# A change to a kernel

A Trainium2 kernel in Tile. Each change is traced through the code before it is run; then its result is given, and at the end why.

## The reference

~~~python
import numpy as np
import jax
import jax.numpy as jnp
def _softmax(x, axis=-1):
    return jax.nn.softmax(x, axis=axis)
def _gelu(x):
    return jax.nn.gelu(x, approximate=True)
def _silu(x):
    return jax.nn.silu(x)
def _sigmoid(x):
    return jax.nn.sigmoid(x)
def _layernorm(x, axis=-1, eps=1e-05):
    m = jnp.mean(x, axis=axis, keepdims=True)
    v = jnp.var(x, axis=axis, keepdims=True)
    return (x - m) / jnp.sqrt(v + eps)
def _scatter_add(tgt, idx, src, axis=0):
    return tgt.at[idx].add(src)
def _segment_sum(src, seg, n):
    return jax.ops.segment_sum(src, seg, n)
kernel_name = 'mk_gnn_resnorm_d1_gnn_r8_2c994b'
def setup_inputs(seed: int=0):
    np.random.seed(seed)
    _w = jnp.asarray
    def _rec_inputs():
        import jax
        import jax.numpy as jnp
        _gk = jax.random.key(seed)
        x = -0.0005121 + 1.001 * jax.random.normal(jax.random.fold_in(_gk, 1), (6250, 64), jnp.float32)
        _s = jax.random.randint(jax.random.fold_in(_gk, 2), (100000,), 0, 6250, jnp.int32)
        _d = jax.random.randint(jax.random.fold_in(_gk, 3), (100000,), 0, 6250, jnp.int32)
        _loop = jnp.arange(6250, dtype=jnp.int32)
        src = jnp.concatenate([_s, _d, _loop])
        dst = jnp.concatenate([_d, _s, _loop])
        _o = jnp.argsort(dst, stable=True)
        src = src[_o]
        dst = dst[_o]
        edge_attr_64 = 0.000189758 + 1.00013 * jax.random.normal(jax.random.fold_in(_gk, 12), (206250, 64), jnp.float32)
        return (x, src, dst, edge_attr_64)
    x, src, dst, edge_attr_64 = _rec_inputs()
    def _L0_gnn_setup():
        import jax, jax.numpy as jnp
        import numpy as np
        N_NODES = 6250
        N_EDGES = 100000
        IN_NODE = 64
        IN_EDGE = 64
        HIDDEN = 128
        OUT_NODE = 64
        def _linear_params(key, fan_in, fan_out):
            k1, k2 = jax.random.split(key)
            bound = 1.0 / np.sqrt(fan_in)
            W = jax.random.uniform(k1, (fan_out, fan_in), jnp.float32, -bound, bound)
            b = jax.random.uniform(k2, (fan_out,), jnp.float32, -bound, bound)
            return (W, b)
        key = jax.random.key(seed)
        ks = jax.random.split(key, 10)
        src_node_features = jax.random.normal(ks[0], (N_NODES, IN_NODE), jnp.float32)
        edge_index = jax.random.randint(ks[1], (2, N_EDGES), 0, N_NODES, dtype=jnp.int32).astype(jnp.int64)
        edge_attr = jax.random.normal(ks[2], (N_EDGES, IN_EDGE), jnp.float32)
        u = jax.random.normal(ks[3], (1, 16), jnp.float32)
        batch = jnp.zeros((N_NODES,), jnp.int64)
        W1a, b1a = _linear_params(ks[4], IN_NODE + IN_EDGE, HIDDEN)
        W1b, b1b = _linear_params(ks[5], HIDDEN, OUT_NODE)
        W2a, b2a = _linear_params(ks[6], IN_NODE + OUT_NODE, HIDDEN)
        W2b, b2b = _linear_params(ks[7], HIDDEN, OUT_NODE)
        Wr, br = _linear_params(ks[8], OUT_NODE + IN_NODE, OUT_NODE)
        return {'src_node_features': src_node_features, 'edge_index': edge_index, 'edge_attr': edge_attr, 'u': u, 'batch': batch, 'W1a': W1a, 'b1a': b1a, 'W1b': W1b, 'b1b': b1b, 'W2a': W2a, 'b2a': b2a, 'W2b': W2b, 'b2b': b2b, 'Wr': Wr, 'br': br}
    _L0_gnn_all = _L0_gnn_setup()
    _L0_gnn_in = {k: v for k, v in _L0_gnn_all.items() if k in ('u', 'W1a', 'b1a', 'W1b', 'b1b', 'W2a', 'b2a', 'W2b', 'b2b', 'Wr', 'br')}
    del _L0_gnn_all
    return {'x': x, 'src': src, 'dst': dst, 'edge_attr_64': edge_attr_64, 'L0_gnn_u': _L0_gnn_in['u'], 'L0_gnn_W1a': _L0_gnn_in['W1a'], 'L0_gnn_b1a': _L0_gnn_in['b1a'], 'L0_gnn_W1b': _L0_gnn_in['W1b'], 'L0_gnn_b1b': _L0_gnn_in['b1b'], 'L0_gnn_W2a': _L0_gnn_in['W2a'], 'L0_gnn_b2a': _L0_gnn_in['b2a'], 'L0_gnn_W2b': _L0_gnn_in['W2b'], 'L0_gnn_b2b': _L0_gnn_in['b2b'], 'L0_gnn_Wr': _L0_gnn_in['Wr'], 'L0_gnn_br': _L0_gnn_in['br']}
def reference(x, src, dst, edge_attr_64, L0_gnn_u, L0_gnn_W1a, L0_gnn_b1a, L0_gnn_W1b, L0_gnn_b1b, L0_gnn_W2a, L0_gnn_b2a, L0_gnn_W2b, L0_gnn_b2b, L0_gnn_Wr, L0_gnn_br):
    import jax
    import jax.numpy as jnp
    def _L0_gnn_ref(src_node_features, edge_index, edge_attr, u, batch, W1a, b1a, W1b, b1b, W2a, b2a, W2b, b2b, Wr, br):
        import jax, jax.numpy as jnp
        import numpy as np
        N_NODES = 6250
        N_EDGES = 100000
        IN_NODE = 64
        IN_EDGE = 64
        HIDDEN = 128
        OUT_NODE = 64
        def _linear_params(key, fan_in, fan_out):
            k1, k2 = jax.random.split(key)
            bound = 1.0 / np.sqrt(fan_in)
            W = jax.random.uniform(k1, (fan_out, fan_in), jnp.float32, -bound, bound)
            b = jax.random.uniform(k2, (fan_out,), jnp.float32, -bound, bound)
            return (W, b)
        n_nodes = src_node_features.shape[0]
        row, col = (edge_index[0], edge_index[1])
        msg = jnp.concatenate([src_node_features[col], edge_attr], axis=1)
        h = jax.nn.relu(msg @ W1a.T + b1a)
        h = h @ W1b.T + b1b
        sums = jax.ops.segment_sum(h, row, num_segments=n_nodes)
        counts = jax.ops.segment_sum(jnp.ones((h.shape[0],), h.dtype), row, num_segments=n_nodes)
        agg = sums / jnp.maximum(counts, 1.0)[:, None]
        z = jnp.concatenate([src_node_features, agg], axis=1)
        z = jax.nn.relu(z @ W2a.T + b2a)
        z = z @ W2b.T + b2b
        out = jnp.concatenate([z, src_node_features], axis=1) @ Wr.T + br
        return out
    edge_index = jnp.stack([src, dst])
    batch0 = jnp.zeros((6250,), jnp.int32)
    x = _layernorm(x + _L0_gnn_ref(x, edge_index, edge_attr_64, L0_gnn_u, batch0, L0_gnn_W1a, L0_gnn_b1a, L0_gnn_W1b, L0_gnn_b1b, L0_gnn_W2a, L0_gnn_b2a, L0_gnn_W2b, L0_gnn_b2b, L0_gnn_Wr, L0_gnn_br), axis=-1)
    return x
_drawn_inputs = setup_inputs
def setup_inputs(seed=0):
    import zlib
    import numpy as np
    out = dict(_drawn_inputs(seed))
    spreads = {}
    factors = {'edge_attr_64': 8.0,
     'L0_gnn_W1a': 8.0,
     'L0_gnn_b1a': 30.821,
     'L0_gnn_W1b': 8.0,
     'L0_gnn_b1b': 58.172,
     'L0_gnn_b2a': 28.271,
     'L0_gnn_b2b': 11.011,
     'L0_gnn_br': 4.291}
    for name, (base, spread) in spreads.items():
        noise = np.random.default_rng([zlib.crc32(name.encode()), seed]).standard_normal(out[name].shape)
        drawn = base * np.exp(spread * noise) if base else spread * noise
        out[name] = jnp.asarray(drawn.astype(out[name].dtype))
    for name, factor in factors.items():
        out[name] = (out[name] * factor).astype(out[name].dtype)
    return out
~~~

## The kernel

This version passes the check below. Parts that the changes do not touch are left out, as marked.

~~~python
from contextlib import ExitStack
import concourse.bass as bass
import concourse.tile as tile
from concourse import mybir
from concourse._compat import with_exitstack
from concourse.masks import make_identity
F32 = mybir.dt.float32
BF16 = mybir.dt.bfloat16
I32 = mybir.dt.int32
U16 = mybir.dt.uint16
AF = mybir.ActivationFunctionType
ALU = mybir.AluOpType
# ... lines 13 to 39 left out
):
# ... lines 41 to 44 left out
    NT = E // P
# ... lines 46 to 69 left out
    before = const.tile([P, P], F32, name="before")
    nc.vector.tensor_scalar(before, diff_i, 0.0, None, op0=ALU.is_gt)
# ... lines 72 to 207 left out
    ):
# ... lines 209 to 232 left out
        def scatter(idx, data):
# ... lines 234 to 239 left out
            tc.declare_no_dep(s.ins, group="slots", reason="each slot is written once")
# ... lines 241 to 311 left out
                    nc.tensor.matmul(ps[:, r, :], oh[:, r, j, :], rt[:, r, j, : D + 1], start=True, stop=True)
                if was is None:
                    nc.vector.tensor_copy(acc[:, :, j, :], ps)
                else:
                    for r in range(RUNS):
                        t = r * RUN + t0 + j
                        nc.vector.scalar_tensor_tensor(
                            acc[:, r, j, :], was[:, r, :], keep[:, t : t + 1], ps[:, r, :],
                            op0=ALU.mult, op1=ALU.add,
                        )
                was = acc[:, :, j, :]
            nc.scalar.dma_start(sums_v[:, :, t0 : t0 + RED, :], acc)
        nc.vector.tensor_copy(ends_at, was)
    with (
        tc.tile_pool(name="node1", bufs=1) as n1,
        tc.tile_pool(name="nw", bufs=3) as nw,
        tc.tile_pool(name="nw_ps", bufs=2, space=PSUM) as nps,
    ):
        for b in range(NB):
            nc.gpsimd.indirect_dma_start(
                out=agg[:, b, :],
                out_offset=None,
                in_=sums,
                in_offset=bass.IndirectOffsetOnAxis(ap=lastidx[:, b : b + 1], axis=0),
            )
        for r in range(RUNS - 1):
            part = n1.tile([P, NB, D + 1], F32, name="part")
            nc.vector.tensor_tensor(
                part,
                ends_at[:, r : r + 1, :].to_broadcast([P, NB, D + 1]),
                cross[:, r, :, None].to_broadcast([P, NB, D + 1]),
                op=ALU.mult,
            )
            nc.vector.tensor_add(agg, agg, part)
        xb = n1.tile([P, NB, D], F32, name="xb")
        nc.vector.tensor_add(xb, zin[:, :, :D], br_t[:, None, :].to_broadcast([P, NB, D]))
        rc = n1.tile([P, NB], F32, name="rc")
        y = n1.tile([P, NB, D], F32, name="y")
        mv = n1.tile([P, NB, 2], F32, name="mv")
        for b0 in range(0, NB, SUB):
            n = min(SUB, NB - b0)
            bs = slice(b0, b0 + n)
            nc.vector.tensor_scalar(rc[:, bs], agg[:, bs, D], 1.0, None, op0=ALU.max)
            nc.vector.reciprocal(rc[:, bs], rc[:, bs])
            nc.vector.tensor_tensor(
                zin[:, bs, D:], agg[:, bs, :D], rc[:, bs, None].to_broadcast([P, n, D]), op=ALU.mult
            )
            tr = nps.tile([P, SUB * P], F32, name="ntr")
            for j in range(n):
                nc.tensor.transpose(tr[:, j * P : (j + 1) * P], zin[:, b0 + j, :], ident)
            zT = nw.tile([P, SUB * P], F32, name="zT")
            nc.vector.tensor_copy(zT[:, : n * P], tr[:, : n * P])
            p1 = nps.tile([P, SUB * P], F32, name="np1")
            nc.tensor.matmul(p1[:, : n * P], w2a_t, zT[:, : n * P], start=True, stop=True)
            z1 = nw.tile([P, SUB * P], F32, name="z1")
            nc.scalar.activation(z1[:, : n * P], p1[:, : n * P], AF.Relu, bias=b2a_t)
            p2 = nps.tile([D, SUB * P], F32, name="np2")
            nc.tensor.matmul(p2[:, : n * P], w2b_t, z1[:, : n * P], start=True, stop=True)
            z2 = nw.tile([D, SUB * P], F32, name="z2")
            nc.scalar.activation(z2[:, : n * P], p2[:, : n * P], AF.Identity, bias=b2b_t)
            p3 = nps.tile([P, SUB, D], F32, name="np3")
            for j in range(n):
                js = slice(j * P, (j + 1) * P)
                nc.tensor.matmul(p3[:, j, :], z2[:, js], wrz_t, start=True, stop=False)
                nc.tensor.matmul(p3[:, j, :], zT[:D, js], wrx_t, start=False, stop=True)
            nc.vector.tensor_add(y[:, bs, :], p3[:, :n, :], xb[:, bs, :])
            st = nw.tile([P, SUB, 6], F32, name="st")
            for j in range(n):
                nc.vector.bn_stats(st[:, j, :], y[:, b0 + j, :])
                nc.vector.bn_aggr(mv[:, b0 + j, :], st[:, j, :])
        rstd = n1.tile([P, NB], F32, name="rstd")
        nc.scalar.activation(rstd, mv[:, :, 1], AF.Sqrt, bias=eps)
        nc.vector.reciprocal(rstd, rstd)
        for b in range(NB):
            nc.vector.tensor_scalar(
                y[:, b, :], y[:, b, :], mv[:, b, 0:1], rstd[:, b : b + 1], op0=ALU.subtract, op1=ALU.mult
            )
        nc.sync.dma_start(out[: NF * P].rearrange("(b p) f -> p b f", p=P), y[:, :NF, :])
        nc.sync.dma_start(out[NF * P :], y[:REM, NF, :])
NG = 13
# ... lines 392 to 398 stand in the diff
BIG = 2.0**20
LATE = 4
BUFS = 3
RD = 6
# ... lines 403 to 409 stand in the diff
REST = 336
AT = (5, 12)
AHEAD, FREE, EACH = 2, 30, 42
FAR = -1000.0
def order_of(ngr):
    return [i * STEP % ngr for i in range(ngr)]
@with_exitstack
def fast_path(
    ctx: ExitStack,
    tc: tile.TileContext,
    flag: bass.AP,
    xT: bass.AP,
    srcT: bass.AP,
    dst: bass.AP,
    first: bass.AP,
    edgeT: bass.AP,
    w1b: bass.AP,
    w2b: bass.AP,
    w1aT: bass.AP,
    b1a: bass.AP,
    w1bT: bass.AP,
    b1b: bass.AP,
    w2aT: bass.AP,
    b2a: bass.AP,
    w2bT: bass.AP,
    b2b: bass.AP,
    wrT: bass.AP,
    br: bass.AP,
    out: bass.AP,
):
    nc = tc.nc
    D, N = xT.shape
    H = w1aT.shape[1]
    NT = srcT.shape[1]
    E = NT * P
    NB = N // P + 1
    NGR = NT // NG
    REM = N - (NB - 1) * P
    NE = len(EPOCHS)
    W = H + 2
    BLK = NG
    HALF = -(-NB // 2)
    T = BLK + 1
    order = order_of(NGR)
    assert NT % NG == 0 and NGR == sum(EPOCHS) and HEAD % BLK == 0 and sorted(order) == list(range(NGR))
    class Epoch:
        pass
    class Step:
        def __init__(self, epoch, at, lo, hi):
            self.epoch, self.at, self.lo, self.hi = epoch, at, lo, hi
    def by_bin(of_bin, of_rest):
        return [of_bin] * (NB - 1) + [of_rest]
    def edges_of(b, n):
        nodes = min(N, (b + 1) * P) - b * P
        mean = n * BLK * P * nodes * (1 / N - 1 / E)
        return nodes, mean, SPREAD * mean**0.5
    def low_of(b, n):
        _, mean, dev = edges_of(b, n)
        return max(0, int(mean - dev)) // P
    epochs, at_blk = [], 0
    for e, n in enumerate(EPOCHS):
        ep_ = Epoch()
        ep_.first, ep_.end = at_blk, at_blk + n
        at_blk += n
        taken = order[ep_.first : ep_.end]
        def top_of(b):
            nodes, mean, dev = edges_of(b, n)
            own = [
                min((g + 1) * N / NGR, b * P + nodes) - max(g * N / NGR, b * P)
                for g in taken
            ]
            own = sum(v for v in own if v > 0)
            rest = E % N if b == NB - 1 and NGR - 1 in taken else 0
            return -(-int(mean + own + rest + dev + 2 * SPREAD) // P)
        ep_.cap = by_bin(max(top_of(b) for b in range(NB - 1)), top_of(NB - 1))
        ep_.low = by_bin(low_of(0, n), low_of(NB - 1, n))
        ep_.steps, lo = [], by_bin(0, 0)
        for t in FULL if e == 0 else ():
            at = next(k for k in range(n) if low_of(0, k) >= t)
            hi_ = by_bin(t, low_of(NB - 1, at))
            ep_.steps.append(Step(ep_, at, lo, hi_))
            lo = hi_
        assert all(a <= b for a, b in zip(lo, ep_.low))
        ep_.steps.append(Step(ep_, ep_.end, lo, ep_.cap))
        epochs.append(ep_)
    steps = [st for ep_ in epochs for st in ep_.steps]
    PADT = max(c - l for ep_ in epochs[:BUFS] for c, l in zip(ep_.cap, ep_.low))
    STRIDE = max(epochs[0].cap) * P
    for e, ep_ in enumerate(epochs[BUFS:]):
        assert all(a >= b for a, b in zip(epochs[e % BUFS].cap, ep_.cap))
    const = ctx.enter_context(tc.tile_pool(name="fconst", bufs=1))
    dram = ctx.enter_context(tc.tile_pool(name="fdram", bufs=1, space=DRAM))
    buffers = [dram.tile([NB * STRIDE, W], F32, name=f"rows{i}") for i in range(BUFS)]
    for e, ep_ in enumerate(epochs):
        ep_.rows = buffers[e % BUFS]
    relt = dram.tile([NGR, NG * P], BF16, name="relt")
    ytab = dram.tile([NB * P, H], F32, name="ytab")
    by_edge = ctx.enter_context(ExitStack())
    ep = by_edge.enter_context(tc.tile_pool(name="fedge", bufs=1))
    base_i = const.tile([1, NGR], I32, name="base_i")
    nc.sync.dma_start(base_i, first.rearrange("(o g) -> o g", o=1))
    rt_all = ep.tile([P, READS, RD * W], F32, name="rt")
    rts = [rt_all[:, i, :].rearrange("p (t f) -> p t f", f=W) for i in range(READS)]
    def lent(i, n):
        return rt_all.rearrange("p i f -> p (i f)")[:, i : i + n]
    src_i = lent(0, NT).bitcast(I32)
    nc.sync.dma_start(src_i[:, :HEAD], srcT[:, :HEAD])
    near_i = const.tile([P, NEAR], I32, name="near_i")
    nc.sync.dma_start(near_i[D:, :], first[:NEAR].rearrange("(o g) -> o g", o=1).to_broadcast([WIN, NEAR]))
    def load(ap, name):
        t = const.tile(list(ap.shape), F32, name=name)
        nc.sync.dma_start(t, ap)
        return t
    def column(ap, name):
        t = const.tile([ap.shape[0], 1], F32, name=name)
        nc.sync.dma_start(t, ap.rearrange("(p o) -> p o", o=1))
        return t
# ... lines 527 to 533 stand in the diff
    zT = const.tile([P, NB * P], F32, name="zT")
    near = lent(2 * NT + NG * P * 3 // 2, NEAR * WIN).rearrange("p (g w) -> p g w", w=WIN)
    nc.vector.memset(zT[:D, N:], 0.0)
    iota_i = const.tile([P, P], I32, name="iota_i")
    nc.gpsimd.iota(iota_i, pattern=[[1, P]], base=0, channel_multiplier=0)
    diff_i = const.tile([P, P], I32, name="diff_i")
    nc.gpsimd.iota(diff_i, pattern=[[1, P]], base=0, channel_multiplier=-1)
    eye_b = const.tile([P, P], F32, name="eye_b")
    nc.vector.tensor_scalar(eye_b, diff_i, 0.0, BIG, op0=ALU.is_equal, op1=ALU.mult)
    ones = const.tile([P, P], F32, name="ones")
    nc.vector.memset(ones, 1.0)
    part_i = const.tile([P, 1], I32, name="part_i")
    nc.gpsimd.iota(part_i, pattern=[[0, 1]], base=0, channel_multiplier=1)
    part_f = const.tile([P, 1], F32, name="part_f")
    nc.vector.tensor_copy(part_f, part_i)
    nc.gpsimd.memset(near[: D + 1], 1.0)
    for e, ep_ in enumerate(epochs):
        ep_.tot = const.tile([P, 2 * HALF], F32, name=f"tot{e}")
    win_i = const.tile([1, NGR], I32, name="win_i")
    nc.vector.tensor_scalar(win_i, base_i, float(N - WIN), None, op0=ALU.min)
    hi = ep.tile([P, NT], BF16, name="hi")
    lo = ep.tile([P, NT], BF16, name="lo")
    rowidx = ep.tile([P, NT], I32, name="rowidx")
    def bins(c0, c1):
        tmp_i = lent(NT, NT)[:, c0:c1].bitcast(I32)
        nc.vector.tensor_scalar(tmp_i, src_i[:, c0:c1], 7, None, op0=ALU.arith_shift_right)
        nc.vector.tensor_copy(hi[:, c0:c1], tmp_i)
        nc.vector.tensor_scalar(tmp_i, src_i[:, c0:c1], P - 1, None, op0=ALU.bitwise_and)
        nc.scalar.copy(lo[:, c0:c1], tmp_i)
    ident = const.tile([P, P], F32, name="ident")
    make_identity(nc, ident)
    padrow = const.tile([P, PADT * W], F32, name="padrow")
    nc.gpsimd.memset(padrow, 0.0)
    eps = const.tile([P, 1], F32, name="eps")
    nc.gpsimd.memset(eps, EPS)
    part = const.tile([P, NB, H + 1], F32, name="part")
    with (
        tc.tile_pool(name="orow", bufs=1) as op,
        tc.tile_pool(name="oh", bufs=3) as ohp,
        tc.tile_pool(name="node", bufs=4) as nodep,
        tc.tile_pool(name="cps", bufs=1, space=PSUM) as cpp,
        tc.tile_pool(name="slotp", bufs=1, space=PSUM) as slpp,
        tc.tile_pool(name="sps", bufs=2, space=PSUM) as spp,
        tc.tile_pool(name="hps", bufs=3, space=PSUM) as hp,
    ):
        by_slot = ctx.enter_context(ExitStack())
        rp = by_slot.enter_context(tc.tile_pool(name="rhs", bufs=1))
        slp = by_slot.enter_context(tc.tile_pool(name="slot", bufs=2))
        slp1 = by_slot.enter_context(tc.tile_pool(name="slot1", bufs=1))
        rest = const.tile([P, REST], F32, name="rest")
        orows = [op.tile([P, BLK, W], F32, name=f"orow{i}") for i in range(ROWS)]
        for r in orows:
            nc.gpsimd.memset(r[:, :, H], 1.0)
        rhss = [rp.tile([P, NG * P], F32, name=f"rhs{i}") for i in range(EDGES)]
        def edges(g):
            nc.sync.dma_start(rhss[g % EDGES][:D, :], edgeT[:, g * NG * P : (g + 1) * NG * P])
        dst_i = lent(2 * NT, NG * P)[:NGR].bitcast(I32)
        rel = lent(2 * NT + NG * P, NG * P // 2)[:NGR].bitcast(BF16)
        out_of = const.tile([P, 2], F32, name="out_of")
        nc.vector.memset(out_of, 0.0)
        at_i = const.tile([NGR, 1], I32, name="at_i")
        at_f = const.tile([NGR, 1], F32, name="at_f")
        def load_x():
            half = NB // 2 * P
            nc.sync.dma_start(
                zT[D : D + 1, :].rearrange("o (b p) -> o b p", p=P), ones[:1, None, :].to_broadcast([1, NB, P])
            )
            nc.sync.dma_start(zT[:D, :half], xT[:, :half])
            nc.sync.dma_start(zT[:D, half:N], xT[:, half:])
        def load_dst():
            nc.sync.dma_start(at_i, first.rearrange("(g o) -> g o", o=1))
            nc.sync.dma_start(dst_i, dst.rearrange("(g e) -> g e", e=NG * P))
        def places_in_windows():
            nc.vector.tensor_scalar(at_f, at_i, float(N - WIN), None, op0=ALU.min)
            nc.vector.tensor_scalar(rel, dst_i, at_f, None, op0=ALU.subtract)
            nc.sync.dma_start(relt, rel)
        yv = ytab.rearrange("(b p) h -> p b h", p=P)
        def y_rows(b_lo, b_hi):
            for b0 in range(b_lo, b_hi, SUB):
                n = min(SUB, b_hi - b0)
# ... lines 614 to 640 left out
        near_f = steady[:, P + 2 + HALF * T :][:, :NEAR]
# ... lines 642 to 753 left out
        def group(g):
            rhs = rhss[g % EDGES]
            if g < NEAR:
                all_of = dst[g * NG * P : (g + 1) * NG * P].rearrange("(o e) -> o e", o=1)
                s = nc.sync.dma_start(rhs[D:, :].bitcast(I32), all_of.to_broadcast([WIN, NG * P]))
                edges(g)
                w = nc.sync.value_load(win_i[0:1, g : g + 1], min_val=0, max_val=N - WIN)
                nc.sync.dma_start(near[:D, g, :], xT[:, bass.ds(w, WIN)])
                return rhs, None, mv[g % MV]
            edges(g)
            half = NG * P // 2
            rel = rhs[D:, :].bitcast(BF16).rearrange("p (h e) -> p h e", h=2)[:, :, half:]
            s = nc.sync.dma_start(
                rel, relt[g : g + 1, :].rearrange("o (h e) -> o h e", h=2).to_broadcast([WIN, 2, half])
            )
            w = nc.sync.value_load(win_i[0:1, g : g + 1], min_val=0, max_val=N - WIN)
            m = mv[g % MV]
            nc.sync.dma_start(m[D:, :], ytab[bass.ds(w, WIN), :])
            return rhs, rel, m
        def columns(g):
            rhs, rel, _ = made[g]
            if g < NEAR:
# ... lines 776 to 784 left out
        def window(g):
            ps = hp.tile([P, H], F32, name="h_ps")
            nc.tensor.matmul(ps[D:, :], near[: D + 1, g, :], w1x_t, start=True, stop=True)
            nc.scalar.copy(mv[g % MV][D:, :], ps[D:, :])
        made = {}
        def hidden(k, parts):
            orow = orows[k % ROWS]
            rhs, _, m = made[k]
# ... lines 793 to 798 left out
        def scatter(ep_, k):
            e, orow = epochs.index(ep_), orows[k % ROWS]
            for j in range(BLK):
# ... lines 802 to 808 left out
                tc.declare_no_dep(s.ins, group=f"slots{e}", reason="each slot is written once")
# ... lines 810 to 814 left out
                for i, st in enumerate(ep_.steps[:-1]):
                    if st.at <= k:
                        tc.declare_no_dep(s.ins, group=f"reads{i}", reason="later edges have later slots")
                if k < EARLY:
                    tc.declare_no_dep(s.ins, group="cleared", reason="no edge has these slots yet")
# ... lines 820 to 827 left out
        def clear(e, i):
# ... lines 829 to 832 left out
            for b0, b1 in parts:
# ... lines 834 to 840 left out
                if e == 0:
                    tc.declare_no_dep(s.ins, group="slots0", reason="no edge has these slots yet")
                    tc.add_to_no_dep_group("cleared", s.ins)
                    cleared.append(s.ins)
        def read(k, st, b0, nb, t0, n):
            rt = rts[state["rt"] % READS][:, : nb * n, :]
# ... lines 847 to 851 left out
            if st is not st.epoch.steps[-1]:
                for j in range(st.at, k + 1):
                    tc.declare_no_dep(s.ins, group=f"block{j}", reason="later edges have later slots")
# ... lines 855 to 905 left out
            for b, nb, t0, n in reads_of(st):
                c = nb * (st.hi[b] - st.lo[b])
                if t0 == st.lo[b]:
                    if not res or bins_ + nb > SUMS or tiles + c > TILES:
                        res.append([])
                        bins_, tiles = 0, 0
                    bins_, tiles = bins_ + nb, tiles + c
                res[-1].append((b, nb, t0, n))
            return res
        class Sums:
            def __init__(self, k, st, reads):
                self.st, self.reads = st, [(*r, read(k, st, *r)) for r in reads]
                self.b0 = reads[0][0]
                self.nb = reads[-1][0] + reads[-1][1] - self.b0
        issued, marked, totals = [], [], []
        def mark():
            if issued:
                g = issued.pop(0)
                g.oh = nodes_of(g.st, g.reads)
                marked.append(g)
        def collect(n):
            while len(totals) > n:
                g = totals.pop(0)
                to = part[:, g.b0 : g.b0 + g.nb, :]
                if g.st is steps[0]:
                    nc.scalar.copy(to, g.ps[:, : g.nb, :])
                else:
                    nc.vector.tensor_add(to, to, g.ps[:, : g.nb, :])
        def sum_next():
            if not marked:
                mark()
            g = marked.pop(0)
            g.ps = spp.tile([P, SUMS, H + 1], F32, name="sum_ps")
            summed(g.st, g.reads, g.oh, lambda b: g.ps[:, b - g.b0, :])
            totals.append(g)
            mark()
            collect(1)
            return g
        epoch_of = [ep_ for ep_ in epochs for _ in range(ep_.end - ep_.first)]
        groups_at = [[] for _ in range(NGR + LATE)]
        for st, after in zip(steps, steps[1:]):
            grs = groups_of(st)
            n = after.at - st.at
            for i in range(n):
                groups_at[st.at + LATE + i] = [(st, g) for g in grs[i * len(grs) // n : (i + 1) * len(grs) // n]]
        to_issue = []
        def rest_of(k):
            tiles = sum(nb * n for _, g in groups_at[min(k + AHEAD, NGR - 1)] for _, nb, _, n in g)
            return max(2, round((4 * (BLK + tiles) - FREE) / EACH))
        rests = [rest_of(k) for k in range(NGR)]
        def issue(k):
            while to_issue and sum(len(g.reads) for g in issued + marked) + len(to_issue[0][1]) <= READS:
                issued.append(Sums(k, *to_issue.pop(0)))
        clears = {5 + 2 * i: (0, i) for i in range(CLEAR)}
        for e in range(1, BUFS):
            clears.update({8 * e + 2 + 2 * i: (e, i) for i in range(CLEAR)})
        assert max(clears) < EPOCHS[0] and 5 + 2 * CLEAR <= EARLY
        nq = zT
        xr = const.tile([P, NB, D], F32, name="xr")
        def nodes_ahead(b0):
            n = min(SUB, NB - b0)
            cols = slice(b0 * P, (b0 + n) * P)
            qp = hp.tile([P, SUB * P], F32, name="h_ps")
            nc.tensor.matmul(qp[:, : n * P], w2x_t, zT[: D + 1, cols], start=True, stop=True)
            xp = hp.tile([P, 2, SUB, D], F32, name="h_ps")
            for j in range(n):
                b = slice((b0 + j) * P, (b0 + j + 1) * P)
                nc.tensor.matmul(xp[:, 0, j, :], zT[: D + 1, b], wrx_t, start=True, stop=True)
            nc.vector.tensor_scalar(nq[:, cols], qp[:, : n * P], -1.0, None, op0=ALU.mult)
            nc.scalar.copy(xr[:, b0 : b0 + n, :], xp[:, 0, :n, :])
            for j in range(n):
                b = slice((b0 + j) * P, (b0 + j + 1) * P)
                nc.tensor.matmul(xp[:, 1, j, :], nq[:, b], nwzz_t, start=True, stop=True)
            nc.vector.tensor_add(xr[:, b0 : b0 + n, :], xr[:, b0 : b0 + n, :], xp[:, 1, :n, :])
        in_order = ctx.enter_context(ExitStack())
        in_order.enter_context(
            tc.manual_schedule(
                engines={
                    mybir.EngineType.PE, mybir.EngineType.Activation, mybir.EngineType.DVE, mybir.EngineType.SP,
                    mybir.EngineType.Pool,
# ... lines 986 to 1000 stand in the diff
            if k == 0:
                hidden(k, ((0, 4), (4, 3), (7, 3), (10, 3)))
                window(1)
                columns(1)
                ahead = bins_of(1)
            if k + 1 < NGR:
                counts = counts_of(*ahead)
            if k > 0:
# ... lines 1009 to 1023 stand in the diff
            if k == 1:
                wn1b, wn2b = load(w1b, "wn1b"), load(w2b, "wn2b")
                b1b_c, b2b_c = column(b1b, "b1b_c"), column(b2b, "b2b_c")
                w2x_t = const.tile([D + 1, H], F32, name="w2x_t")
                nc.sync.dma_start(w2x_t[:D, :], w2aT[:D])
                nc.sync.dma_start(w2x_t[D:, :], b2a.rearrange("(o p) -> o p", o=1))
                w2m_t = load(w2aT[D:], "w2m_t")
                wrz_t = load(wrT[:D], "wrz_t")
                wrx_t = const.tile([D + 1, D], F32, name="wrx_t")
                nc.sync.dma_start(wrx_t[:D, :], wrT[D:])
                nc.sync.dma_start(wrx_t[D:, :], br.rearrange("(o p) -> o p", o=1))
            if k == 4:
                wps = hp.tile([P, P], F32, name="h_ps")
                nc.tensor.matmul(wps, wn1b, w2m_t, start=True, stop=True)
                wam_t = const.tile([P, P], F32, name="wam_t")
                nc.vector.tensor_copy(wam_t, wps)
                wps = hp.tile([P, D], F32, name="h_ps")
                nc.tensor.matmul(wps, wn2b, wrz_t, start=True, stop=True)
                wzz_t = const.tile([P, D], F32, name="wzz_t")
                nc.vector.tensor_copy(wzz_t, wps)
                nwzz_t = const.tile([P, D], F32, name="nwzz_t")
                nc.vector.tensor_scalar(nwzz_t, wps, -1.0, None, op0=ALU.mult)
                wps = hp.tile([P, H + D], F32, name="h_ps")
                nc.tensor.matmul(wps[D : D + 1, :H], b1b_c, w2m_t, start=True, stop=True)
                nc.tensor.matmul(wps[D : D + 1, H:], b2b_c, wrz_t, start=True, stop=True)
                nc.vector.tensor_add(w2x_t[D:, :], w2x_t[D:, :], wps[D : D + 1, :H])
                nc.vector.tensor_add(wrx_t[D:, :], wrx_t[D:, :], wps[D : D + 1, H:])
                nc.vector.tensor_add(wrx_t[:D, :], wrx_t[:D, :], ident[:D, :D])
            if 0 <= k - PRE < -(-NB // SUB):
                nodes_ahead((k - PRE) * SUB)
# ... lines 1054 to 1059 stand in the diff
                    issue(k)
                if i == 0 and k + 1 < NGR:
                    slots(k + 1, counts)
                if i == min(1, max(due, 1) - 1):
                    if k > 0:
                        hidden(k, ((10, 3),))
                    made.pop(k)
# ... lines 1067 to 1075 stand in the diff
            to_issue += groups_at[k]
            issue(k)
            while issued or marked:
                sum_next()
                issue(k)
        last = steps[-1]
        NF = N // P
        by_slot.close()
        with tc.tile_pool(name="nw", bufs=3) as nw:
            class Nodes:
                def __init__(self, g):
                    self.b0, self.nb = g.b0, g.nb
                    self.bins = slice(g.b0, g.b0 + g.nb)
                    self.cols = slice(g.b0 * P, (g.b0 + g.nb) * P)
                def means(self):
                    rc = nw.tile([P, SUMS], F32, name="rc")[:, : self.nb]
                    nc.vector.tensor_scalar(rc, part[:, self.bins, H], 1.0, None, op0=ALU.max)
                    nc.vector.reciprocal(rc, rc)
                    self.agg = nw.tile([P, SUMS, H], F32, name="agg")
                    for j in range(self.nb):
                        nc.scalar.activation(
                            self.agg[:, j, :], part[:, self.b0 + j, :H], AF.Copy, scale=rc[:, j : j + 1]
                        )
                def turned(self):
                    tr = hp.tile([P, SUMS * P], F32, name="h_ps")
                    for j in range(self.nb):
                        nc.tensor.transpose(tr[:, j * P : (j + 1) * P], self.agg[:, j, :], ident)
                    self.aT = nw.tile([P, SUMS * P], F32, name="aT")[:, : self.nb * P]
                    nc.scalar.copy(self.aT, tr[:, : self.nb * P])
                def layer(self):
                    p1 = hp.tile([P, SUMS * P], F32, name="h_ps")[:, : self.nb * P]
                    nc.tensor.matmul(p1, wam_t, self.aT, start=True, stop=True)
                    nc.vector.tensor_max(nq[:, self.cols], nq[:, self.cols], p1)
                def residual(self):
                    p3 = hp.tile([P, SUMS, D], F32, name="h_ps")
                    for j in range(self.nb):
                        b = slice((self.b0 + j) * P, (self.b0 + j + 1) * P)
                        nc.tensor.matmul(p3[:, j, :], nq[:, b], wzz_t, start=True, stop=True)
                    y = self.y = nw.tile([P, SUMS, D], F32, name="y")
                    nc.vector.tensor_add(y[:, : self.nb, :], p3[:, : self.nb, :], xr[:, self.bins, :])
                    st = nw.tile([P, SUMS, 6], F32, name="st")
                    self.mvr = nw.tile([P, SUMS, 2], F32, name="mvr")
                    for j in range(self.nb):
                        nc.vector.bn_stats(st[:, j, :], y[:, j, :])
                    for j in range(self.nb):
                        nc.vector.bn_aggr(self.mvr[:, j, :], st[:, j, :])
                def written(self):
                    n, y, mvr, b0 = self.nb, self.y, self.mvr, self.b0
                    rstd = nw.tile([P, SUMS], F32, name="rstd")
                    nc.scalar.activation(rstd[:, :n], mvr[:, :n, 1], AF.Sqrt, bias=eps)
                    nc.vector.reciprocal(rstd[:, :n], rstd[:, :n])
                    off = nw.tile([P, SUMS], F32, name="off")
                    nc.vector.scalar_tensor_tensor(
                        off[:, :n], mvr[:, :n, 0], -1.0, rstd[:, :n], op0=ALU.mult, op1=ALU.mult
                    )
                    for j in range(n):
                        nc.scalar.activation(
                            y[:, j, :], y[:, j, :], AF.Identity, bias=off[:, j : j + 1], scale=rstd[:, j : j + 1]
                        )
                    full = min(n, NF - b0)
                    if full > 0:
                        nc.sync.dma_start(
                            out[b0 * P : (b0 + full) * P].rearrange("(b p) f -> p b f", p=P), y[:, :full, :]
                        )
                    if full < n:
                        nc.sync.dma_start(out[NF * P :], y[:REM, full, :])
            to_issue += [(last, g) for g in groups_of(last)]
            n_last, on_way = len(to_issue), []
            for i in range(n_last + 5):
                issue(NGR)
                if i < n_last:
                    on_way.append(Nodes(sum_next()))
                else:
                    collect(0)
                issue(NGR)
                for lag, stage in enumerate(("means", "turned", "layer", "residual", "written"), 1):
                    if 0 <= i - lag < n_last:
                        getattr(on_way[i - lag], stage)()
            in_order.close()
            nc.vector.tensor_scalar(bad[:, 0:1], out_of[:, 0:1], 0.0, None, op0=ALU.is_lt)
            nc.vector.tensor_scalar(bad[:, 1:2], out_of[:, 1:2], float(WIN - 1), None, op0=ALU.is_gt)
            for ep_ in epochs:
                wrong(ep_.tot, ep_.cap, ALU.is_gt, nw)
                wrong(ep_.tot, ep_.low, ALU.is_lt, nw)
            past = nw.tile([P, 1], F32, name="past")
            nc.vector.tensor_scalar(past, part_f, float(REM), None, op0=ALU.is_ge)
            cnt_all = nw.tile([P, NB], F32, name="cnt_all")
            nc.vector.tensor_copy(cnt_all, part[:, :, H])
            nc.vector.tensor_add(cnt_all[:, NB - 1 :], cnt_all[:, NB - 1 :], past)
            none = nw.tile([P, NB], F32, name="none")
            nc.vector.tensor_scalar(
                none, cnt_all, 0.5, None, op0=ALU.is_lt, op1=ALU.add, accum_out=bad[:, 2:3]
            )
            assert state["bad"] <= NBAD
            bad_ps = slpp.tile([P, NBAD], F32, name="cnt_ps")
            nc.tensor.matmul(bad_ps, ones, bad, start=True, stop=True)
            sum_bad = nw.tile([P, 1], F32, name="sum_bad")
            nc.vector.tensor_reduce(sum_bad, bad_ps, axis=mybir.AxisListType.X, op=ALU.add)
            nc.vector.tensor_scalar(flag, sum_bad, 1.0e6, None, op0=ALU.min)
    by_edge.close()
_WEIGHTS = ["W1a", "b1a", "W1b", "b1b", "W2a", "b2a", "W2b", "b2b", "Wr", "br"]
def kernel(**inputs):
    import numpy as np
    import concourse.bacc as bacc
    from concourse.bass_utils import run_bass_kernel_spmd
    x, src, dst, edge = (np.asarray(inputs[k]) for k in ("x", "src", "dst", "edge_attr_64"))
    n, e = x.shape[0], src.shape[0]
    rest = -e % (P * GRP)
    src = np.pad(src, (0, rest), constant_values=n)
    dst = np.pad(dst, (0, rest), constant_values=n - 1)
    edge = np.pad(edge, ((0, rest), (0, 0)))
    of = (np.asarray(order_of(src.size // (P * NG)))[:, None] * (P * NG) + np.arange(P * NG)).reshape(-1)
    src_o, dst_o, edge_o = src[of], dst[of], edge[of]
    arrays = {
        "x": x,
        "src": src,
        "dst": dst,
        "edge": edge,
        "xT": x.T,
        "srcT": src_o.reshape(-1, P).T,
        "dst_o": dst_o,
        "first": dst_o[:: P * NG],
        "edgeT": edge_o.T,
    }
    for k in ("W1b", "W2b"):
        arrays[k.lower()] = np.asarray(inputs["L0_gnn_" + k])
# ... lines 1202 to 1208 stand in the diff
    }
    ap = {k[3:]: v for k, v in ap.items()}
    out = nc.dram_tensor("out_dram", x.shape, F32, kind="ExternalOutput").ap()
    weights = [ap[k] for k in _WEIGHTS]
    with tile.TileContext(nc) as tc:
        with tc.tile_pool(name="flag", bufs=1) as fp:
            flag = fp.tile([P, 1], I32, name="flag")
            fast_path(
                tc, flag, *[ap[k] for k in ("xT", "srcT", "dst_o", "first", "edgeT", "w1b", "w2b")], *weights, out
            )
            odd = nc.values_load(flag[0:1, 0:1], min_val=0, max_val=1000000)
            with tc.If(odd > 0):
                general_path(tc, *[ap[k] for k in ("x", "src", "dst", "edge")], *weights, out)
    return run_bass_kernel_spmd(nc, [arrays], core_ids=[0]).results[0]["out_dram"]
~~~

## The check

Each version is built for the chip and then run in the instruction-level simulator with its race detector on. The run must end, and the outputs must be finite and agree with the reference within bounds. A version can fail by a data race, a semaphore race, a deadlock, NaN or inf, wrong values, a read of memory that it has not written, or a refusal by the build. The simulator fills memory that was never written with NaN and refuses most reads of bytes that still belong to an earlier tile. Tile gives a tile its slot at its first write; tiles of one tag take their slots in the order in which the code first writes them, while other ready work may be reordered; a deadlock over slots is found when the kernel is built. The race detector takes semaphore waits and drains, with what follows from them, as order. Queue order serves between TensorE's matmuls and transposes, except in the row-tile case below; on another engine it does not order a compute instruction's write after an earlier compute instruction's read, whatever the distance. It also counts as data races, when nothing orders them, two engines on one PSUM bank and 32-partition quadrant, reads included; two matmuls from different row tiles of one tiling mode into one bank and quadrant; and two Pool instructions in which different Q7 cores both read or both write the same 16 partitions, the cores being counted from each operand's start partition. A wait on an engine's compute instruction covers its earlier compute instructions. Most reads of SBUF or PSUM bytes last written under another tensor's name are refused, padding included.

## Change 1, to the kernel above

~~~diff
--- before.py
+++ after.py
@@ -392,7 +392,7 @@
 WIN = 64
 STEP = 77
 EPOCHS = (82, 17, 14, 7, 4)
-NEAR = 8
+NEAR = 9
 Y_AHEAD = 32
 HEAD = 117
 FULL = (4, 8, 12, 16, 18)
@@ -403,7 +403,7 @@
 SUMS, TILES = 3, 14
 SEG = 9
 PRE = 6
-ROWS, EDGES, READS = 5, 4, 9
+ROWS, EDGES, READS = 5, 5, 9
 SPREAD = 4.8
 EARLY = 14
 CLEAR = 4
@@ -527,7 +527,7 @@
     w1x_t = const.tile([D + 1, H], F32, name="w1x_t")
     nc.scalar.dma_start(w1x_t[:D, :], w1aT[:D])
     nc.scalar.dma_start(w1x_t[D:, :], b1a.rearrange("(o p) -> o p", o=1))
-    MV = 4
+    MV = EDGES
     mvs = const.tile([P, MV, H], F32, name="mv")
     nc.scalar.dma_start(mvs[:D], w1aT[D:, None, :].to_broadcast([D, MV, H]))
     mv = [mvs[:, i, :] for i in range(MV)]
@@ -986,15 +986,13 @@
                 }
             )
         )
-        for g in range(3):
+        for g in range(EDGES - 1):
             made[g] = group(g)
         window(0)
         counts = counts_of(*bins_of(0))
         columns(0)
         slots(0, counts)
         for k, ep_ in enumerate(epoch_of):
-            if k + 3 < NGR:
-                made[k + 3] = group(k + 3)
             due = len(issued) + len(marked) + len(to_issue)
             to_issue += groups_at[k]
             nc.scalar.copy(orows[k % ROWS][:, :, H + 1], lo[:, k * BLK : (k + 1) * BLK])
@@ -1009,15 +1007,15 @@
                 hidden(k, ((0, 4), (4, 3), (7, 3)))
             if k + 2 < NEAR:
                 window(k + 2)
-            if k == NEAR - 6:
+            if k == NEAR - EDGES - 2:
                 load_x()
                 load_dst()
             if k + 2 < NGR:
                 columns(k + 2)
                 ahead = bins_of(k + 2)
-            if k == NEAR - 5:
+            if k == NEAR - EDGES - 1:
                 nc.sync.dma_start(src_i[:, HEAD:], srcT[:, HEAD:])
-            if k == NEAR - 2:
+            if k == NEAR - EDGES + 2:
                 bins(HEAD, NT)
                 for i, o in enumerate((ALU.min, ALU.max)):
                     nc.vector.tensor_reduce(out_of[:NGR, i : i + 1], rel, axis=mybir.AxisListType.X, op=o)
@@ -1054,6 +1052,8 @@
             if k in clears:
                 clear(*clears[k])
             issue(k)
+            if k + EDGES - 1 < NGR:
+                made[k + EDGES - 1] = group(k + EDGES - 1)
             for i in range(max(due, 1)):
                 if due > 0:
                     sum_next()
@@ -1067,9 +1067,9 @@
                     scatter(ep_, k)
             if due == 0:
                 collect(0)
-            if k == NEAR - 5:
+            if k == NEAR - EDGES - 1:
                 y_rows(0, Y_AHEAD)
-            if k == NEAR - 4:
+            if k == NEAR - EDGES:
                 y_rows(Y_AHEAD, NB)
                 places_in_windows()
         for k in range(NGR, NGR + LATE):
@@ -1202,7 +1202,7 @@
     for k in _WEIGHTS:
         arrays[k] = np.asarray(inputs["L0_gnn_" + k]).T
     arrays = {f"in_{k}": np.ascontiguousarray(a) for k, a in arrays.items()}
-    nc = bacc.Bacc("TRN2", target_bir_lowering=False, num_devices=1)
+    nc = bacc.Bacc("TRN2", target_bir_lowering=False, num_devices=1, dynamic_dma_scratch_size=8192)
     ap = {
         k: nc.dram_tensor(k, a.shape, mybir.dt.from_np(a.dtype), kind="ExternalInput").ap()
         for k, a in arrays.items()
~~~

### Trace

1. The hunks in order.
   - `NEAR` 8→9: widens `near`, `near_i`, `near_f` and the run of groups that use `window`.
   - `EDGES` 4→5: one more `rhs` buffer.
   - `MV = EDGES`: 4→5 rows of `mvs`.
   - Prologue: `range(3)` becomes `range(4)`, and `group(k + 3)` at the loop top goes.
   - `load_x`/`load_dst` at `NEAR - EDGES - 2`, the `src_i` tail at `NEAR - EDGES - 1`, `bins` and the `out_of` reduction at `NEAR - EDGES + 2`.
   - `group(k + EDGES - 1)` now follows `issue(k)`.
   - `y_rows` at `NEAR - EDGES - 1` and `NEAR - EDGES`, the latter with `places_in_windows`.
   - `dynamic_dma_scratch_size=8192` on the builder object.

2. Constants. `EPOCHS` sums to 82+17+14+7+4 = 124 = NGR, NG = 13, so NT = 1612. N = 6250 gives NB = 49, HALF = 25, T = 14. W = 130, RD = 6, READS = 9.

3. Does the wider `near` leave `rt_all`? `rt_all` has 9·780 = 7020 columns. `near` starts at 2·1612 + 1664·3/2 = 3224+2496 = 5720 and takes 9·64 = 576, ending at 6296. It lies inside. `dst_i` is 3224..4888 and `rel` 4888..5720, so neither overlaps it. The tail now crosses 6240 into read buffer 8. The first `read` comes only after `steps[0]`: its end needs `low_of(0, k) >= 4`, so 34·k less 4.8 deviations must reach 512, about k = 18 or later, plus LATE. The last use of `near` is `window(8)` at k = 6. Buffer 8 is filled long after that.

4. Who writes the new column of `near`? `nc.gpsimd.memset(near[: D + 1], 1.0)` covers all nine, row D included. `group(8)` takes the `g < NEAR` branch and writes `near[:D, 8, :]` from `xT`. `window(8)` then reads `near[: D + 1, 8, :]`. `near_i` loads `first[:NEAR]`, nine values. `near_f` starts at column 128+2+350 = 480 of `steady`. Nine columns end at 489, within one 512-element bank if `steady` is a PSUM bank. Its allocation and the write of `near_f` are in left-out lines.

5. Lead of the groups. Prologue: groups 0, 1, 2, 3. Trip k = 0: `columns(1)`, `window(1)`, `window(2)`, `columns(2)` use made entries 1 and 2; afterwards `group(4)`. k = 1: `window(3)` and `columns(3)` use group 3; then `group(5)`. k = 2 uses group 4, made at k = 0. In a middle trip, k = 50, `columns(52)` uses the group made at k = 48. Last: k = 119 makes group 123, and k = 120 makes none since 124 < 124 is false. `columns(123)` comes at k = 121. No lookup of `made` is missing.

6. Is a `rhs` or `mv` buffer overwritten while needed? At k, `group(k+4)` uses index (k+4)%5 = (k-1)%5. The last `hidden(k-1, ((10, 3),))` and `made.pop(k-1)` were traced in trip k-1, so those reads precede this write in the code and Tile records the write-after-read. Live entries k..k+4 have five distinct indices. The remaining `hidden(k, ((10, 3),))` of the same trip reads index k%5, not the one being filled. For k = 0, `group(4)` takes the unused buffer 4.

7. `mv` halves. The broadcast into `mvs[:D]` has shape [D, MV, H] and so fills the fifth row. For g < 9, `window(g)` writes `mv[g % 5][D:]`: `window(8)` at k = 6 writes row 3, last used by group 3. `group(9)` at k = 5 writes row 4 from `ytab`, and `hidden(4)` finished in trip 4. `window(7)` at k = 5 is row 2 and `window(8)` is row 3, with no collision. `group(13)`, the next user of row 3, is traced at k = 9, after `hidden(8)` in trip 8.

8. Is `relt`/`ytab` written before the first far group? The first far group is 9, at k = 5 after `issue(5)`. Both `y_rows` calls occur at k = 3 and k = 4, the second over 32..49, and `places_in_windows` is at k = 4. The data they need: `load_x` and `load_dst` at k = 9-5-2 = 2. All precede in code. DRAM writes and reads go through tracked tiles. The Trainium skill states that DMAs on one queue are not ordered among themselves and need the completion semaphore; Tile supplies it from the recorded dependency, and these accesses have no `declare_no_dep` in printed lines.

9. `src_i`. The tail load is at k = 3, `bins(HEAD, NT)` at k = 6. HEAD = 117 covers blocks 0..8. `bins_of(8)` at k = 6 stays within 104..116; `bins_of(9)` comes at k = 7, after `bins`. The orow copy of `lo` for block 9 is at k = 9. The reduction over `rel` at k = 6 follows its write at k = 4. Suspicion closed by those indices.

10. `zT` is rewritten through `nq = zT` from k = PRE = 6. `y_rows` read it at k = 3 and 4, and no later `window` uses `zT`; it uses `near`. The weights loaded at k = 1 are used at k = 4, unmoved.

11. Can the moved `group` deadlock the manually ordered SP queue? Every data wait it takes is on instructions earlier in the code, such as `hidden(k-1)` or the y rows of k = 4. With all five engines in code order, data dependencies point backwards, and each tile that `group` writes is the only one of its tag. The old place at the loop top held up `issue(k)`; the new one follows it. The later pool `nw` is opened after `by_slot.close()`, unchanged. A cycle has no edge to start from.

12. SBUF space. `rhs4` adds 1664·4 = 6656 bytes per partition, `mvs` adds 512, `near_i` 4 before padding; `near` is lent. That is 7172, or about 7200 padded. The Trainium skill's SBUF page gives 16 KiB per partition as the descriptor scratch; setting 8192 frees 8192. The net is about 1000 bytes less use, provided the former value was that default.

13. Does half the scratch suffice? The Trainium skill's hang page warns of too many descriptors for the carveout on the Pool queue. Descriptors are 16 bytes, so 8192 bytes hold 512 per partition over the 16 partitions of a ring. The printed indirect DMA in the general path gathers 128 rows. Scatter bodies are left out, but their indices come in columns of 128. The `clear` body is left out too; its queue and descriptor count cannot be formed. The builder's handling of the smaller size is likewise not printed.

14. Weighing. The riskiest new access is `group(k + 4)` refilling the buffers of k-1; `hidden(k-1, ((10, 3),))` in the previous trip closes it. Stage shifts keep every producer ahead of its consumer. What remains open is `steady`'s width, any unseen lent region past 6240, and the smaller ring. None shows a fault in printed lines, so the forecast is a pass.

Verdict before the run: it passes the check (chance of passing: 83 in 100).

### Result

The version passed the check. It also gave the right result on a Trainium2 chip.

## Why change 1 passed

A near version produced NaN or inf:

~~~text
NonfiniteError: relt_67 has 106496 nan elements, 100%
~~~

From that version to this one:

~~~diff
--- before.py
+++ after.py
@@ -393,5 +393,5 @@
 STEP = 77
 EPOCHS = (82, 17, 14, 7, 4)
-NEAR = 8
+NEAR = 9
 Y_AHEAD = 32
 HEAD = 117
@@ -1008,5 +1008,5 @@
             if k + 2 < NEAR:
                 window(k + 2)
-            if k == NEAR - 6:
+            if k == NEAR - EDGES - 2:
                 load_x()
                 load_dst()
@@ -1014,7 +1014,7 @@
                 columns(k + 2)
                 ahead = bins_of(k + 2)
-            if k == NEAR - 5:
+            if k == NEAR - EDGES - 1:
                 nc.sync.dma_start(src_i[:, HEAD:], srcT[:, HEAD:])
-            if k == NEAR - 2:
+            if k == NEAR - EDGES + 2:
                 bins(HEAD, NT)
                 for i, o in enumerate((ALU.min, ALU.max)):
@@ -1068,7 +1068,7 @@
             if due == 0:
                 collect(0)
-            if k == NEAR - 5:
+            if k == NEAR - EDGES - 1:
                 y_rows(0, Y_AHEAD)
-            if k == NEAR - 4:
+            if k == NEAR - EDGES:
                 y_rows(Y_AHEAD, NB)
                 places_in_windows()
~~~

The riskiest spot is the first group that reads the DRAM tables. `group(g)` takes the table branch once `g < NEAR` is false, copying from `relt[g : g + 1, :]` and then from `ytab`. With five `EDGES` it is called as `group(k + EDGES - 1)`, four trips ahead and in the middle of trip k. `places_in_windows()`, which writes `relt`, and `y_rows(Y_AHEAD, NB)` stand at the end of trip 4.

In this version `NEAR` is 9. `k == NEAR - EDGES` is trip 4, and the first table reader, `group(9)`, is issued in trip 5. Writer precedes reader, so the tracked dependency orders the two DMAs.

The near version keeps `NEAR = 8`, with `k == NEAR - 4`, also trip 4. There `group(8)` is issued in trip 4, before that trip's tail, so nothing has yet written `relt`. The message fits: 106496 = 64 × 1664, one row of 13 × 128 places broadcast to `WIN` = 64 partitions, all NaN. The new expressions give the same trips as the old ones did at 8; what changes is that group 8 is now a near group. `NEAR = 9` with the old `NEAR - 4` would put the tail in trip 5, again behind `group(9)` (not run).

The rule is from the code and the check: where no earlier tile has used the bytes, a read traced before their only write finds unwritten memory, filled with NaN.

The trace in hindsight. Step 8 decided it: the first far group is 9, made in trip 5, after `places_in_windows` in trip 4. Steps 5 to 7 correctly close the reuse of the five `rhs` and `mv` buffers.

Step 3 is false in "34·k": `edges_of` multiplies by `(1 / N - 1 / E)`, with E = 206336, so the mean is about 33.05 per block, and `low_of(0, k)` first reaches 4 at k = 20. Its conclusion stands.

Steps 4 and 13 rested partly on left-out lines: `steady`'s allocation, and the `clear` and `scatter` bodies. Step 12 assumed the old scratch was 16 KiB. The result settles that the build finds space, and the chip run that the 8192-byte scratch sufficed in that run.

To carry over. When a prefetch moves further ahead in a manually ordered loop, recompute the trip and the place within it of the first reader of each table, and compare both with the trip and place of that table's last writer.
